# A change to a kernel

A Trainium2 kernel in raw Bass. Each change is traced through the code before it is run; then its result is given, and at the end why.

## The inputs

From the reference program:

~~~python
kernel_name = 'mk_rec_standalone_d1_rec_124048'
_drawn_inputs = setup_inputs
def setup_inputs(seed: int = 0):
    np.random.seed(seed)
    _w = jnp.asarray
    def _rec_inputs():
        import jax
        import jax.numpy as jnp
        _rk = jax.random.key(seed)
        r_inputs = -0.0002422 + 0.999987 * jax.random.normal(jax.random.fold_in(_rk, 1), (16384, 50, 64), jnp.float32)
        r_domain_ids = jax.random.randint(jax.random.fold_in(_rk, 2), (16384,), 1, 9, jnp.int32)
        return r_inputs, r_domain_ids
    r_inputs, r_domain_ids = _rec_inputs()
    def _L0_rec_setup():
        import jax, jax.numpy as jnp
        import numpy as np
        B, F, E, H, D = (8192, 50, 64, 2, 8)
        HD = E // H
        EPS = 1e-06
        key = jax.random.key(seed)
        ks = jax.random.split(key, 8)
        std = 0.05
        inputs = jax.random.normal(ks[0], (B, F, E), jnp.float32)
        domain_ids = jax.random.randint(ks[1], (B,), 1, D + 1)
        W_Query_domains = jax.random.normal(ks[2], (D, E, E), jnp.float32) * std
        W_key = jax.random.normal(ks[3], (E, E), jnp.float32) * std
        W_Value = jax.random.normal(ks[4], (E, E), jnp.float32) * std
        W_Res = jax.random.normal(ks[5], (E, E), jnp.float32) * std
        ln_scale = jax.random.normal(ks[6], (D, E), jnp.float32) * std
        ln_bias = jax.random.normal(ks[7], (D, E), jnp.float32) * std
        return dict(inputs=inputs, domain_ids=domain_ids, W_Query_domains=W_Query_domains, W_key=W_key, W_Value=W_Value, W_Res=W_Res, ln_scale=ln_scale, ln_bias=ln_bias)
    _L0_rec_all = _L0_rec_setup()
    _L0_rec_in = {k: v for k, v in _L0_rec_all.items() if k in ('W_Query_domains', 'W_key', 'W_Value', 'W_Res', 'ln_scale', 'ln_bias', )}
    del _L0_rec_all
    return {
        "r_inputs": r_inputs,
        "r_domain_ids": r_domain_ids,
        "L0_rec_W_Query_domains": _L0_rec_in["W_Query_domains"],
        "L0_rec_W_key": _L0_rec_in["W_key"],
        "L0_rec_W_Value": _L0_rec_in["W_Value"],
        "L0_rec_W_Res": _L0_rec_in["W_Res"],
        "L0_rec_ln_scale": _L0_rec_in["ln_scale"],
        "L0_rec_ln_bias": _L0_rec_in["ln_bias"],
    }
def setup_inputs(seed=0):
    import zlib
    import numpy as np
    out = dict(_drawn_inputs(seed))
    spreads = {}
    factors = {}
    for name, (base, spread) in spreads.items():
        noise = np.random.default_rng([zlib.crc32(name.encode()), seed]).standard_normal(out[name].shape)
        drawn = base * np.exp(spread * noise) if base else spread * noise
        out[name] = jnp.asarray(drawn.astype(out[name].dtype))
    for name, factor in factors.items():
        out[name] = (out[name] * factor).astype(out[name].dtype)
    return out
~~~

## The kernel

This version passes the check below. Parts that the changes do not touch are left out, as marked.

~~~python
from contextlib import ExitStack
import concourse.bass as bass
from concourse import mybir
ALU = mybir.AluOpType
ACT = mybir.ActivationFunctionType
F32 = mybir.dt.float32
I32 = mybir.dt.int32
AX_X = mybir.AxisListType.X
F, E, H, D = 50, 64, 2, 8
HD = E // H
EPS = 1e-6
P = 128
PC = 5
GS = 2 * PC
U = 5
ITS = 5
NP = PC * U * ITS
SB = 2 * NP
FI = F // ITS
TOK = 2 * F
W = PC * TOK
HW_ = W // 2
PIECE = FI * E
RING = 2 * NP
ROUND = float(3 << 22)
LUMPS = [(0, 4), (4, 3), (7, 3)]
BUF3 = [0, 1, 2, 0, 1]
AGO3 = [2, 2, 5, 3, 3]
OHB = 4
GQ = 4
def windows_to_spans(windows):
    edges = sorted({e for w in windows.values() for e in w})
    for lo, hi in zip(edges, edges[1:]):
        on = {n for n, (a, b) in windows.items() if a <= lo and hi <= b}
        if on:
            yield lo, hi, on
def over(eng, windows, body):
    for lo, hi, on in windows_to_spans(windows):
        if hi - lo == 1:
            body(lo, on)
        else:
            with eng.Fori(lo, hi) as t:
                body(t, on)
def ge(eng, sem, value):
    if isinstance(value, int) and value <= 0:
        return
    eng.wait_ge(sem, value)
def build(nc, x, ids, w_q, w_k, w_v, w_res, ln_scale, ln_bias, out):
    B = x.shape[0]
    C = B // P
    NBLK = -(-(B + D * (GS - 1)) // SB)
    SLOTS = NBLK * SB
    NG = SLOTS // GS
    NI = NBLK * ITS
    a_tab = nc.dram_tensor("a_scratch", [D, P, 2 * P], F32, kind="Internal").ap()
    gb_tab = nc.dram_tensor("gb_scratch", [D, 2 * E], F32, kind="Internal").ap()
    x_rows = x.rearrange("b (q f) e -> (b q) (f e)", q=ITS)
    out_rows = out.rearrange("b (q f) e -> (b q) (f e)", q=ITS)
    with ExitStack() as ctx:
        def sb(name, shape, dt=F32):
            return ctx.enter_context(nc.sbuf_tensor(name, shape, dt))
        def sem(name):
            return ctx.enter_context(nc.semaphore(name))
        ps_t, ps_s, ps_pt, ps_v, ps_av, ps_rt, ps_xt, ps_bk = (
            ctx.enter_context(nc.psum_tensor(n, [P, 512], F32))
            for n in ("ps_t", "ps_s", "ps_pt", "ps_v", "ps_av", "ps_rt", "ps_xt", "ps_bk"))
        a_banks = [(ps_av, ps_rt), (ps_xt, ps_bk)]
        ident = sb("ident", [P, P])
        perm_id = sb("perm_id", [P, P])
        wv = sb("wv", [P, E])
        wres = sb("wres", [P, P])
        vmask = sb("vmask", [P, 2])
        mhalf = sb("mhalf", [P, 2 * FI])
        idx_tab = sb("idx_tab", [P, NI * 2], I32)
        dom_tab = sb("dom_tab", [P, NBLK], I32)
        gdom = sb("gdom", [1, NG], I32)
        xin = sb("xin", [P, 2, FI, E])
        xint = sb("xint", [P, FI, 2, E])
        xt = sb("xt", [P, F, RING])
        xbd = sb("xbd", [P, 3, PC, 2, F])
        a_sb = sb("a_sb", [P, U, 2 * P])
        t_sb = sb("t_sb", [P, 3, PC, H, F])
        e_sb = sb("e_sb", [P, U, W])
        pt_sb = sb("pt_sb", [P, 3, W])
        vbd = sb("vbd", [P, U, PC, H, 2, HD])
        rt_sb = sb("rt_sb", [P, U, F, PC])
        yt = sb("yt", [P, F, RING])
        yst = sb("yst", [P, FI, NP])
        r_sb = sb("r_sb", [P, 2, FI, E])
        c_sb = sb("c_sb", [P, 2, FI, E])
        sq_sb = sb("sq_sb", [P, 2, FI, E])
        n_sb = sb("n_sb", [P, 2, FI, E])
        o_sb = sb("o_sb", [P, 2, FI, E])
        gb_sb = sb("gb_sb", [P, 2, E])
        mx = sb("mx", [P, U, 2 * PC])
        sm = sb("sm", [P, U, 2 * PC])
        rc = sb("rc", [P, U, 2 * PC])
        lsum = sb("lsum", [P, 2 * FI])
        lmean = sb("lmean", [P, 2 * FI])
        lsq = sb("lsq", [P, 2 * FI])
        lvar = sb("lvar", [P, 2 * FI])
        rstd = sb("rstd", [P, 2 * FI])
# ... lines 103 to 107 left out
        def scratch(n, parts=P):
            at[0] += n
            assert at[0] <= F * RING
            return ytf[0:parts, at[0] - n:at[0]]
# ... lines 112 to 137 left out
        xtf = xt[:, :, :].rearrange("p f r -> p (f r)")
# ... lines 139 to 141 left out
        o0 = 3 * NG
        wq_in = xtf[0:E, o0:o0 + D * E].rearrange("p (d o) -> p d o", d=D)
        wqt = xtf[0:E, o0 + D * E:o0 + 2 * D * E].rearrange("p (d o) -> p d o", d=D)
        wk_in = xtf[0:E, o0 + 2 * D * E:o0 + 2 * D * E + E]
        wkt = xtf[0:E, o0 + 2 * D * E + E:o0 + 2 * D * E + 2 * E]
        o0 += 2 * D * E + 2 * E
        a_st = xtf[:, o0:o0 + D * 2 * P].rearrange("p (d n) -> p d n", d=D)
        assert o0 + D * 2 * P <= F * RING
        names = """ids_in w_in wk_in_s wvr_in gb_in_s gb_done samp oh_done perm_mm pool_c
            dve_c act_c cnt_ps wt_ps a_ps a_wr setup_pool setup_dve setup_act
            x_in y_in o_out g_in
            t_mm s_mm rt_mm v_mm pt_mm av_mm xt_mm bk_mm
            t_ev rt_ev v_ev e_exp pt_ev xt_ev bk_ev sq_done
            xc_done xbd_done max_done sub_done sum_done rc_done y_add lsum_done lmean_done c_done lsq_done
            lvar_done n_done e_norm rstd_done x_idx_done o_idx_done g_idx_done pool_go gam_done o_done""".split()
        S = {n: sem(n) for n in names}
        a_in = [sem(f"a_in{u}") for u in range(U)]
        block = ctx.enter_context(nc.Block())
        XT, A_LOAD, FRONT, LAG = (0, NI), (4, NI + 4), (5, NI + 5), (6, NI + 6)
        YST, BK, LN, OUT = (10, NI + 10), (11, NI + 11), (12, NI + 12), (13, NI + 13)
        def lagged(on, u, lag):
            return ("lag" if u < lag else "front") in on
        def chunk(t, u, lag=0):
            return (t - 5) * U + (u - lag)
        @block.sync
        def _(sp):
            sp.dma_start(ids_i, ids.rearrange("(p c) -> p c", p=P)).then_inc(S["ids_in"], 16)
            sp.dma_start(wq_in, w_q.rearrange("d e o -> e d o")).then_inc(S["w_in"], 16)
            sp.dma_start(wk_in, w_k).then_inc(S["wk_in_s"], 16)
            sp.wait_ge(S["setup_pool"], 1)
            for s in range(2):
                sp.dma_start(wv[s * E:(s + 1) * E, :], w_v).then_inc(S["wvr_in"], 16)
                for h in range(H):
                    c0 = h * E + s * HD
                    sp.dma_start(wres[s * E:(s + 1) * E, c0:c0 + HD],
                                 w_res[:, h * HD:(h + 1) * HD]).then_inc(S["wvr_in"], 16)
            sp.dma_start(gb_sb[0:D, 0, :], ln_scale).then_inc(S["gb_in_s"], 16)
            sp.dma_start(gb_sb[0:D, 1, :], ln_bias).then_inc(S["gb_in_s"], 16)
            sp.wait_ge(S["gb_in_s"], 32)
            sp.dma_start(gb_tab, gb_sb[0:D, :, :].rearrange("d a e -> d (a e)")).then_inc(S["gb_done"], 16)
            sp.wait_ge(S["setup_act"], 1)
            sp.dma_start(a_tab.rearrange("d p n -> p d n"), a_st).then_inc(S["a_wr"], 16)
            sp.wait_ge(S["a_wr"], 16)
            sp.wait_ge(S["gb_done"], 16)
            sp.wait_ge(S["setup_dve"], 1)
            def body(t, on):
                for u in range(U):
                    if "a" in on:
                        c = (t - 4) * U + u
                        if "a_wait" in on:
                            sp.wait_ge(S["t_mm"], c - U + 1)
                        d = sp.value_load(gdom[0:1, bass.ds(c, 1)], min_val=0, max_val=D - 1)
                        sp.dma_start(a_sb[:, u, :], a_tab[bass.ds(d, 1), :, :].rearrange("a p n -> p (a n)")
                                     ).then_inc(a_in[u], 16)
                    if u == U - 1 and "yst" in on:
                        j = t - 10
                        sp.wait_ge(S["y_add"], NI * U if "late" in on else (t - 5) * U)
                        if "yst_wait" in on:
                            sp.wait_ge(S["bk_mm"], j * 3)
                        sp.dma_start(yst[:, :, :], yt[:, bass.ds(j % ITS * FI, FI),
                                                      bass.ds(j // ITS % 2 * NP, NP)]).then_inc(S["y_in"], 16)
            over(sp, {"first": (0, 1), "a": A_LOAD, "a_wait": (5, NI + 4), "yst_wait": (11, NI + 10), "yst": YST, "late": (NI + 5, NI + 10)}, body)
        @block.gpsimd
        def _(pool):
            n = [0]
            def link(ins):
                n[0] += 1
                ins.then_inc(S["pool_c"], 1)
                pool.wait_ge(S["pool_c"], n[0])
            link(nc.gpsimd.memset(wres[:, :], 0.0))
            nc.gpsimd.memset(xbd[:, :, :, :, :], 0.0).then_inc(S["setup_pool"], 1)
            link(nc.gpsimd.memset(ident[:, :], 0.0))
            link(nc.gpsimd.affine_select(out=ident[:, :], in_=ident[:, :], compare_op=ALU.not_equal, fill=1.0,
# ... lines 215 to 228 left out
            link(nc.gpsimd.memset(mhalf[:, :], -0.5))
            link(nc.gpsimd.memset(xin[:, :, :, :], 0.0))
            link(nc.gpsimd.memset(o_sb[:, :, :, :], 0.0))
            nc.gpsimd.memset(a_st, 0.0).then_inc(S["setup_pool"], 1)
            pool.wait_ge(S["setup_dve"], 2)
            def gather_x(t):
                nc.gpsimd.tensor_copy(x_idx[:, :], idx_tab[:, bass.ds(t * 2, 2)]).then_inc(S["x_idx_done"], 1)
                pool.wait_ge(S["x_idx_done"], t + 1)
                pool.sem_inc(S["pool_go"], 1)
                for s in range(2):
                    pool.indirect_dma_start(
                        xin[:, s, :, :].rearrange("p f e -> p (f e)"), None, x_rows,
                        bass.IndirectOffsetOnAxis(x_idx[:, s:s + 1], 0),
                        bounds_check=B * ITS - 1, oob_is_err=False).then_inc(S["x_in"], 16)
# ... lines 243 to 248 left out
            def body(t, on):
                if "x0" in on:
                    gather_x(0)
                for u in range(U):
                    if lagged(on, u, 2):
                        c, b = chunk(t, u, 2), (u - 2) % U
                        pool.wait_ge(S["rc_done"], c + 1)
                        v = e_sb[0:TOK, b, :].rearrange("p (g j) -> p g j", j=F)
                        r = rc[0:TOK, b, :].rearrange("p (g a) -> p g a", a=1).to_broadcast([TOK, 2 * PC, F])
                        nc.gpsimd.tensor_tensor(v, v, r, ALU.mult).then_inc(S["e_norm"], 1)
                    if "out" in on and u < GQ:
                        k = t - 13
                        g = 2 * FI // GQ
                        nv, ov = (a[0:NP, :, :, :].rearrange("p s f e -> p (s f) e")[:, u * g:(u + 1) * g, :]
                                  for a in (n_sb, o_sb))
                        if u == 0:
                            pool.wait_ge(S["n_done"], k + 1)
                            pool.wait_ge(S["g_in"], (k + 1) * 16)
                        gam, bet = (gb_sb[0:NP, a:a + 1, :].to_broadcast([NP, g, E]) for a in (0, 1))
                        nc.gpsimd.tensor_tensor(nv, nv, gam, ALU.mult).then_inc(S["gam_done"], 1)
                        if u == 0:
                            ge(pool, S["o_out"], k * 32)
                        pool.wait_ge(S["gam_done"], k * GQ + u + 1)
                        nc.gpsimd.tensor_tensor(ov, nv, bet, ALU.add).then_inc(S["o_done"], 1)
                        if u == GQ - 1:
                            nc.gpsimd.tensor_copy(o_idx[:, :], idx_tab[:, bass.ds(k * 2, 2)]
                                                  ).then_inc(S["o_idx_done"], 1)
                            pool.wait_ge(S["o_idx_done"], k + 1)
                            pool.wait_ge(S["o_done"], (k + 1) * GQ)
                            pool.sem_inc(S["pool_go"], 1)
                            for s in range(2):
                                pool.indirect_dma_start(
                                    out_rows, bass.IndirectOffsetOnAxis(o_idx[:, s:s + 1], 0),
                                    o_sb[:, s, :, :].rearrange("p f e -> p (f e)"), None,
                                    bounds_check=B * ITS - 1, oob_is_err=False).then_inc(S["o_out"], 16)
                    if u == 2 and "ln" in on:
                        k = t - 12
                        pool.wait_ge(S["lvar_done"], k + 1)
                        nc.gpsimd.tensor_tensor(rstd[0:NP, :], lvar[0:NP, :], mhalf[0:NP, :], ALU.pow
                                                ).then_inc(S["rstd_done"], 1)
                    if u == 1 and "x" in on:
                        pool.wait_ge(S["xc_done"], t + 1)
                        gather_x(t + 1)
                    if u == U - 1 and "gb" in on:
                        gather_gb(t - 12)
# ... lines 294 to 297 left out
        def _(dve):
            n = [0]
            def link(ins):
                n[0] += 1
                ins.then_inc(S["dve_c"], 1)
                dve.wait_ge(S["dve_c"], n[0])
# ... lines 304 to 351 left out
            def domains(k, a, b, parts):
                src = None
                for d in range(D - 1):
                    dst = (a, b)[d % 2]
                    if d == 0:
                        link(nc.vector.tensor_scalar(dst, k, gend[0:parts, 0:1], None, ALU.is_ge))
                    else:
                        link(nc.vector.scalar_tensor_tensor(out=dst, in0=k, scalar=gend[0:parts, d:d + 1], in1=src,
                                                            op0=ALU.is_ge, op1=ALU.add))
                    src = dst
                return src
            g = domains(ghk, gd1, gd2, 1)
            nc.vector.tensor_copy(gdom[:, :], g).then_inc(S["setup_dve"], 1)
            link(nc.vector.tensor_scalar(pdiv, pcol, 1.0 / PC, -0.5 + 0.5 / PC, ALU.mult, ALU.add))
            link(nc.vector.tensor_scalar(pcol, pdiv, ROUND, None, ALU.add))
            link(nc.vector.tensor_scalar(pdiv, pcol, ROUND, None, ALU.subtract))
# ... lines 368 to 380 left out
            for q in range(ITS):
                link(nc.vector.tensor_scalar(tab[:, :, q, :], pm_f.rearrange("p (n s) -> p n s", s=2), float(ITS),
                                             float(q), ALU.mult, ALU.add))
            nc.vector.tensor_copy(idx_tab[:, :], pm5).then_inc(S["setup_dve"], 1)
            def body(t, on):
                k = t - 12
                for u in range(U):
                    if lagged(on, u, 5):
                        c, b = chunk(t, u, 5), u
                        dve.wait_ge(S["av_mm"], c + 1)
                        dve.wait_ge(S["rt_ev"], c + 1)
# ... lines 392 to 394 left out
                        for h in range(H):
                            r = slice(h * E, (h + 1) * E)
                            av = ps_av[r, 0:W].rearrange("p (q a i) -> p a i q", q=PC, a=H)[:, h, :, :]
                            last = nc.vector.tensor_tensor(yt[r, :, bass.ds(off, PC)], av, rt_sb[r, b, :, :], ALU.add)
                        last.then_inc(S["y_add"], 1)
                    if "front" in on:
                        c, b = chunk(t, u), BUF3[u]
                        if u == 0 and "xt_on" in on:
                            dve.wait_ge(S["xt_ev"], t * 3)
                        ge(dve, S["s_mm"], c - AGO3[u] + 1)
                        ge(dve, S["v_mm"], c - AGO3[u] + 1)
                        off = c % (U * ITS * 2) * PC
                        for s in range(2):
                            r = slice(s * E, (s + 1) * E)
                            last = nc.vector.tensor_copy(xbd[r, b, :, s, :].rearrange("p q f -> p f q"),
                                                         xt[r, :, bass.ds(off, PC)])
                        last.then_inc(S["xbd_done"], 1)
                    if lagged(on, u, 2):
                        c, b = chunk(t, u, 2), (u - 2) % U
                        dve.wait_ge(S["e_exp"], c + 1)
                        ge(dve, S["rc_done"], c - 4)
                        nc.vector.tensor_reduce(out=sm[0:TOK, b, :], in_=e_sb[0:TOK, b, :].rearrange(
                            "p (g j) -> p g j", j=F), axis=AX_X, op=ALU.add).then_inc(S["sum_done"], 1)
                    sv = ps_s[0:TOK, 0:W].rearrange("p (g j) -> p g j", j=F)
# ... lines 419 to 424 left out
                    if lagged(on, u, 2):
                        c, b = chunk(t, u, 2), (u - 2) % U
                        dve.wait_ge(S["sum_done"], c + 1)
                        ge(dve, S["e_norm"], c - 4)
                        nc.vector.reciprocal(rc[0:TOK, b, :], sm[0:TOK, b, :]).then_inc(S["rc_done"], 1)
                    if lagged(on, u, 1):
                        c, b = chunk(t, u, 1), (u - 1) % U
                        dve.wait_ge(S["max_done"], c + 1)
# ... lines 433 to 436 left out
                    if "ln" in on:
                        rv, cv, qv, nv = (a[0:NP, :, :, :].rearrange("p s f e -> p (s f) e")
                                          for a in (r_sb, c_sb, sq_sb, n_sb))
                        def wide(a):
                            return a[0:NP, :].rearrange("p (g a) -> p g a", a=1).to_broadcast([NP, 2 * FI, E])
                        if u == 0:
                            dve.wait_ge(S["bk_ev"], (k + 1) * 3)
                            nc.vector.tensor_reduce(out=lsum[0:NP, :], in_=rv, axis=AX_X, op=ALU.add
                                                    ).then_inc(S["lsum_done"], 1)
                            dve.wait_ge(S["lsum_done"], k + 1)
                            nc.vector.tensor_scalar(lmean[0:NP, :], lsum[0:NP, :], 1.0 / E, None, ALU.mult
                                                    ).then_inc(S["lmean_done"], 1)
                        if u == 1:
                            dve.wait_ge(S["lmean_done"], k + 1)
                            nc.vector.tensor_tensor(cv, rv, wide(lmean), ALU.subtract).then_inc(S["c_done"], 1)
                        if u == 2:
                            dve.wait_ge(S["sq_done"], k + 1)
                            nc.vector.tensor_reduce(out=lsq[0:NP, :], in_=qv, axis=AX_X, op=ALU.add
                                                    ).then_inc(S["lsq_done"], 1)
                            dve.wait_ge(S["lsq_done"], k + 1)
                            nc.vector.tensor_scalar(lvar[0:NP, :], lsq[0:NP, :], 1.0 / E, EPS, ALU.mult, ALU.add
                                                    ).then_inc(S["lvar_done"], 1)
                        if u == 4:
                            dve.wait_ge(S["rstd_done"], k + 1)
# ... lines 461 to 464 left out
        def _(act):
# ... lines 466 to 470 left out
            for d in range(D):
                act.wait_ge(S["a_ps"], d + 1)
                for s in range(2):
                    for h in range(H):
                        r = slice(s * E, (s + 1) * E)
                        last = nc.scalar.activation(a_st[r, d, h * P + s * E:h * P + (s + 1) * E],
                                                    a_banks[d % 2][h][r, 0:E], ACT.Copy)
                last.then_inc(S["act_c"], 1) if d < D - 1 else last.then_inc(S["setup_act"], 1)
            def body(t, on):
                j = t - 11
                for u in range(U):
                    if lagged(on, u, 4):
                        c, b = chunk(t, u, 4), BUF3[(u - 4) % U]
                        act.wait_ge(S["pt_mm"], c + 1)
                        ge(act, S["av_mm"], c - AGO3[(u - 4) % U] + 1)
# ... lines 486 to 509 left out
                    if "xt" in on and 1 <= u <= 3:
                        f0, nf = LUMPS[u - 1]
                        act.wait_ge(S["xt_mm"], t * 3 + u)
                        if "lag" in on and u == 1:
                            act.wait_ge(S["t_mm"], (t - 5) * U)
                            act.wait_ge(S["rt_mm"], (t - 5) * U)
                            act.wait_ge(S["xbd_done"], (t - 5) * U)
                        nc.scalar.activation(
                            xt[:, bass.ds(t % ITS * FI + f0, nf), bass.ds(t // ITS % 2 * NP, NP)],
# ... lines 519 to 526 left out
                            r_sb[0:NP, :, f0:f0 + nf, :],
                            ps_bk[0:NP, 0:nf * P].rearrange("p (f s e) -> p s f e", f=nf, s=2),
                            ACT.Relu).then_inc(S["bk_ev"], 1)
                    if lagged(on, u, 1):
                        c, b = chunk(t, u, 1), (u - 1) % U
                        act.wait_ge(S["sub_done"], c + 1)
                        nc.scalar.activation(e_sb[0:TOK, b, :], e_sb[0:TOK, b, :], ACT.Exp).then_inc(S["e_exp"], 1)
                    if "xt" in on and u == 0:
                        act.wait_ge(S["x_in"], (t + 1) * 32)
                        ge(act, S["xt_mm"], t * 3)
                        nc.scalar.activation(xint[0:NP, :, :, :].rearrange("p f s e -> p s f e"), xin[0:NP, :, :, :],
                                             ACT.Copy).then_inc(S["xc_done"], 1)
                    if "ln" in on and u == 1:
                        k = t - 12
                        act.wait_ge(S["c_done"], k + 1)
                        ge(act, S["lsq_done"], k)
                        nc.scalar.activation(sq_sb[0:NP, :, :, :].rearrange("p s f e -> p (s f e)"),
                                             c_sb[0:NP, :, :, :].rearrange("p s f e -> p (s f e)"), ACT.Square
                                             ).then_inc(S["sq_done"], 1)
            over(act, {"first": (0, 1), "seventh": (6, 7), "xt": XT, "front": FRONT, "lag": LAG, "bk": BK, "ln": LN}, body)
        @block.tensor
        def _(pe):
            pe.wait_ge(S["setup_pool"], 2)
            pe.wait_ge(S["samp"], 1)
            nc.tensor.matmul(ps_s[:, 0:D], upper, tot, start=True, stop=True)
            nc.tensor.matmul(ps_s[:, D:2 * D], ones[:, 0:P], tot, start=True, stop=True).then_inc(S["cnt_ps"], 1)
# ... lines 553 to 566 left out
            nc.tensor.transpose(ps_pt[0:E, 0:E], wk_in, ident[0:E, 0:E]).then_inc(S["wt_ps"], 1)
            pe.wait_ge(S["act_c"], 2)
            for d in range(D):
                if d >= 2:
                    pe.wait_ge(S["act_c"], d + 1)
                for s in range(2):
                    for h in range(H):
                        r = slice(h * HD, (h + 1) * HD)
                        last = nc.tensor.matmul(a_banks[d % 2][h][s * E:(s + 1) * E, 0:E], wqt[r, d, :], wkt[r, :],
                                                start=True, stop=True)
                last.then_inc(S["a_ps"], 1)
            pe.wait_ge(S["wvr_in"], 6 * 16)
            pe.wait_ge(S["setup_act"], 1)
            pe.wait_ge(S["a_wr"], 16)
            def body(t, on):
                j = t - 11
                for u in range(U):
                    if "front" in on:
                        c = chunk(t, u)
                        if u == 0 and "xt_on" in on:
                            pe.wait_ge(S["xt_ev"], t * 3)
                        off = c % (U * ITS * 2) * PC
                        pe.wait_ge(a_in[u], (t - 4) * 16)
                        ge(pe, S["t_ev"], c)
                        for h in range(H):
                            last = nc.tensor.matmul(ps_t[:, h * HW_:(h + 1) * HW_], a_sb[:, u, h * P:(h + 1) * P],
                                                    xt[:, :, bass.ds(off, PC)].rearrange("p f q -> p q f"),
                                                    start=True, stop=True)
                        last.then_inc(S["t_mm"], 1)
                    if lagged(on, u, 1):
                        c, b = chunk(t, u, 1), BUF3[(u - 1) % U]
                        pe.wait_ge(S["t_ev"], c + 1)
                        pe.wait_ge(S["xbd_done"], c + 1)
# ... lines 600 to 611 left out
                                                    xbd[:, b, q, :, :].rearrange("p s j -> p (s j)"), wv[:, :],
                                                    start=True, stop=True)
                        last.then_inc(S["v_mm"], 1)
                    if "front" in on:
                        c = chunk(t, u)
                        ge(pe, S["rt_ev"], c)
                        nc.tensor.matmul(ps_rt[:, 0:HW_], wres[:, :], xt[:, :, bass.ds(off, PC)],
                                         start=True, stop=True).then_inc(S["rt_mm"], 1)
                    if "xt" in on and 1 <= u <= 3:
                        f0, nf = LUMPS[u - 1]
                        if u == 1:
# ... lines 623 to 653 left out
                                vbd[0:TOK, b, q, :, :, :].rearrange("p h s d -> p (h s d)"),
                                pt_sb[0:TOK, BUF3[b], q * TOK:(q + 1) * TOK], start=True, stop=True)
                        last.then_inc(S["av_mm"], 1)
            over(pe, {"first": (0, 1), "seventh": (6, 7), "xt": XT, "front": FRONT, "lag": LAG, "bk": BK, "xt_on": (0, NI + 1)}, body)
_ARGS = [("r_inputs", "x"), ("r_domain_ids", "ids"), ("L0_rec_W_Query_domains", "w_q"), ("L0_rec_W_key", "w_k"),
         ("L0_rec_W_Value", "w_v"), ("L0_rec_W_Res", "w_res"), ("L0_rec_ln_scale", "ln_scale"),
         ("L0_rec_ln_bias", "ln_bias")]
def kernel(**inputs):
# ... lines 662 to 666 left out
    for name, short in _ARGS:
        a = np.ascontiguousarray(inputs[name])
        arrays[f"in_{short}"] = a
        args[short] = nc.dram_tensor(f"in_{short}", a.shape, mybir.dt.from_np(a.dtype), kind="ExternalInput").ap()
    shape = arrays["in_x"].shape
    args["out"] = nc.dram_tensor("out_y", shape, F32, kind="ExternalOutput").ap()
# ... lines 673 to 676 left out
~~~

## The check

Each version is built for the chip and then run in the instruction-level simulator with its race detector on. The run must end, and the outputs must be finite and agree with the reference within bounds. A version can fail by a data race, a semaphore race, a deadlock, NaN or inf, wrong values, a read of memory that it has not written, or a refusal by the build. The simulator fills memory that was never written with NaN and refuses most reads of bytes that still belong to an earlier tile.

## Change 1, to the kernel above

~~~diff
--- before.py
+++ after.py
@@ -4,6 +4,7 @@
 ALU = mybir.AluOpType
 ACT = mybir.ActivationFunctionType
 F32 = mybir.dt.float32
+F32R = mybir.dt.float32r
 I32 = mybir.dt.int32
 AX_X = mybir.AxisListType.X
 F, E, H, D = 50, 64, 2, 8
@@ -26,6 +27,8 @@
 LUMPS = [(0, 4), (4, 3), (7, 3)]
 BUF3 = [0, 1, 2, 0, 1]
 AGO3 = [2, 2, 5, 3, 3]
+NB3 = [2, 2, 1]
+PARTS = [(0, 1), (1, 0), (0, 0)]
 OHB = 4
 GQ = 4
 def windows_to_spans(windows):
@@ -52,7 +55,6 @@
     SLOTS = NBLK * SB
     NG = SLOTS // GS
     NI = NBLK * ITS
-    a_tab = nc.dram_tensor("a_scratch", [D, P, 2 * P], F32, kind="Internal").ap()
     gb_tab = nc.dram_tensor("gb_scratch", [D, 2 * E], F32, kind="Internal").ap()
     x_rows = x.rearrange("b (q f) e -> (b q) (f e)", q=ITS)
     out_rows = out.rearrange("b (q f) e -> (b q) (f e)", q=ITS)
@@ -68,19 +70,22 @@
         ident = sb("ident", [P, P])
         perm_id = sb("perm_id", [P, P])
         wv = sb("wv", [P, E])
-        wres = sb("wres", [P, P])
+        a_tab = sb("a_tab", [P, D, 2, H, E], F32R)
+        wres = sb("wres", [P, 2, P], F32R)
         vmask = sb("vmask", [P, 2])
-        mhalf = sb("mhalf", [P, 2 * FI])
+        mhalf = sb("mhalf", [P, 1])
         idx_tab = sb("idx_tab", [P, NI * 2], I32)
         dom_tab = sb("dom_tab", [P, NBLK], I32)
-        gdom = sb("gdom", [1, NG], I32)
         xin = sb("xin", [P, 2, FI, E])
         xint = sb("xint", [P, FI, 2, E])
         xt = sb("xt", [P, F, RING])
         xbd = sb("xbd", [P, 3, PC, 2, F])
-        a_sb = sb("a_sb", [P, U, 2 * P])
+        xh = sb("xh", [P, F, PC], F32R)
+        xl = sb("xl", [P, F, PC], F32R)
+        a_sb = sb("a_sb", [P, 3, 2, H, 2, E], F32R)
         t_sb = sb("t_sb", [P, 3, PC, H, F])
         e_sb = sb("e_sb", [P, U, W])
+        gdom = e_sb[P - 1:P, :, :].rearrange("p u w -> p (u w)")[:, 0:NG].bitcast(I32)
         pt_sb = sb("pt_sb", [P, 3, W])
         vbd = sb("vbd", [P, U, PC, H, 2, HD])
         rt_sb = sb("rt_sb", [P, U, F, PC])
@@ -94,9 +99,7 @@
         gb_sb = sb("gb_sb", [P, 2, E])
         mx = sb("mx", [P, U, 2 * PC])
         sm = sb("sm", [P, U, 2 * PC])
-        rc = sb("rc", [P, U, 2 * PC])
         lsum = sb("lsum", [P, 2 * FI])
-        lmean = sb("lmean", [P, 2 * FI])
         lsq = sb("lsq", [P, 2 * FI])
         lvar = sb("lvar", [P, 2 * FI])
         rstd = sb("rstd", [P, 2 * FI])
@@ -145,17 +148,20 @@
         wk_in = xtf[0:E, o0 + 2 * D * E:o0 + 2 * D * E + E]
         wkt = xtf[0:E, o0 + 2 * D * E + E:o0 + 2 * D * E + 2 * E]
         o0 += 2 * D * E + 2 * E
-        a_st = xtf[:, o0:o0 + D * 2 * P].rearrange("p (d n) -> p d n", d=D)
-        assert o0 + D * 2 * P <= F * RING
-        names = """ids_in w_in wk_in_s wvr_in gb_in_s gb_done samp oh_done perm_mm pool_c
-            dve_c act_c cnt_ps wt_ps a_ps a_wr setup_pool setup_dve setup_act
+        a_f32 = xtf[:, o0:o0 + D * H * E].rearrange("p (d h e) -> p d h e", d=D, h=H)
+        o0 += D * H * E
+        wres_f32 = xtf[:, o0:o0 + P]
+        gdom_f = xtf[0:1, o0 + P:o0 + P + NG].bitcast(I32)
+        assert TOK < P and NG <= U * W and o0 + P + NG <= F * RING
+        names = """ids_in w_in wk_in_s wvr_in gb_in_s gb_done gdom_in samp oh_done perm_mm pool_c
+            dve_c act_c cnt_ps wt_ps a_ps setup_pool setup_dve setup_act
             x_in y_in o_out g_in
             t_mm s_mm rt_mm v_mm pt_mm av_mm xt_mm bk_mm
             t_ev rt_ev v_ev e_exp pt_ev xt_ev bk_ev sq_done
-            xc_done xbd_done max_done sub_done sum_done rc_done y_add lsum_done lmean_done c_done lsq_done
+            xc_done xbd_done xh_done xl_done max_done sub_done sum_done rc_done y_add lsum_done c_done lsq_done
             lvar_done n_done e_norm rstd_done x_idx_done o_idx_done g_idx_done pool_go gam_done o_done""".split()
         S = {n: sem(n) for n in names}
-        a_in = [sem(f"a_in{u}") for u in range(U)]
+        a_in = [sem(f"a_in{b}") for b in range(3)]
         block = ctx.enter_context(nc.Block())
         XT, A_LOAD, FRONT, LAG = (0, NI), (4, NI + 4), (5, NI + 5), (6, NI + 6)
         YST, BK, LN, OUT = (10, NI + 10), (11, NI + 11), (12, NI + 12), (13, NI + 13)
@@ -173,26 +179,32 @@
                 sp.dma_start(wv[s * E:(s + 1) * E, :], w_v).then_inc(S["wvr_in"], 16)
                 for h in range(H):
                     c0 = h * E + s * HD
-                    sp.dma_start(wres[s * E:(s + 1) * E, c0:c0 + HD],
+                    sp.dma_start(wres_f32[s * E:(s + 1) * E, c0:c0 + HD],
                                  w_res[:, h * HD:(h + 1) * HD]).then_inc(S["wvr_in"], 16)
             sp.dma_start(gb_sb[0:D, 0, :], ln_scale).then_inc(S["gb_in_s"], 16)
             sp.dma_start(gb_sb[0:D, 1, :], ln_bias).then_inc(S["gb_in_s"], 16)
             sp.wait_ge(S["gb_in_s"], 32)
             sp.dma_start(gb_tab, gb_sb[0:D, :, :].rearrange("d a e -> d (a e)")).then_inc(S["gb_done"], 16)
-            sp.wait_ge(S["setup_act"], 1)
-            sp.dma_start(a_tab.rearrange("d p n -> p d n"), a_st).then_inc(S["a_wr"], 16)
-            sp.wait_ge(S["a_wr"], 16)
             sp.wait_ge(S["gb_done"], 16)
             sp.wait_ge(S["setup_dve"], 1)
+            sp.dma_start(gdom, gdom_f).then_inc(S["gdom_in"], 16)
+            sp.wait_ge(S["gdom_in"], 16)
+            sp.wait_ge(S["setup_pool"], 2)
+            sp.wait_ge(S["setup_dve"], 3)
             def body(t, on):
                 for u in range(U):
                     if "a" in on:
-                        c = (t - 4) * U + u
+                        c, b = (t - 4) * U + u, BUF3[u]
                         if "a_wait" in on:
-                            sp.wait_ge(S["t_mm"], c - U + 1)
+                            sp.wait_ge(S["t_mm"], c - AGO3[u] + 1)
+                        elif u >= AGO3[u]:
+                            sp.wait_ge(S["t_mm"], u - AGO3[u] + 1)
                         d = sp.value_load(gdom[0:1, bass.ds(c, 1)], min_val=0, max_val=D - 1)
-                        sp.dma_start(a_sb[:, u, :], a_tab[bass.ds(d, 1), :, :].rearrange("a p n -> p (a n)")
-                                     ).then_inc(a_in[u], 16)
+                        for s in range(2):
+                            r = slice(s * E, (s + 1) * E)
+                            sp.dma_start(a_sb[r, b, :, :, s, :].bitcast(F32),
+                                         a_tab[r, bass.ds(d, 1), :, :, :].rearrange("p a l h e -> p (a l) h e").bitcast(F32)
+                                         ).then_inc(a_in[b], 16)
                     if u == U - 1 and "yst" in on:
                         j = t - 10
                         sp.wait_ge(S["y_add"], NI * U if "late" in on else (t - 5) * U)
@@ -208,7 +220,7 @@
                 n[0] += 1
                 ins.then_inc(S["pool_c"], 1)
                 pool.wait_ge(S["pool_c"], n[0])
-            link(nc.gpsimd.memset(wres[:, :], 0.0))
+            link(nc.gpsimd.memset(wres_f32, 0.0))
             nc.gpsimd.memset(xbd[:, :, :, :, :], 0.0).then_inc(S["setup_pool"], 1)
             link(nc.gpsimd.memset(ident[:, :], 0.0))
             link(nc.gpsimd.affine_select(out=ident[:, :], in_=ident[:, :], compare_op=ALU.not_equal, fill=1.0,
@@ -229,7 +241,7 @@
             link(nc.gpsimd.memset(mhalf[:, :], -0.5))
             link(nc.gpsimd.memset(xin[:, :, :, :], 0.0))
             link(nc.gpsimd.memset(o_sb[:, :, :, :], 0.0))
-            nc.gpsimd.memset(a_st, 0.0).then_inc(S["setup_pool"], 1)
+            nc.gpsimd.memset(a_sb[:, :, :, :, :, :].bitcast(F32), 0.0).then_inc(S["setup_pool"], 1)
             pool.wait_ge(S["setup_dve"], 2)
             def gather_x(t):
                 nc.gpsimd.tensor_copy(x_idx[:, :], idx_tab[:, bass.ds(t * 2, 2)]).then_inc(S["x_idx_done"], 1)
@@ -254,7 +266,7 @@
                         c, b = chunk(t, u, 2), (u - 2) % U
                         pool.wait_ge(S["rc_done"], c + 1)
                         v = e_sb[0:TOK, b, :].rearrange("p (g j) -> p g j", j=F)
-                        r = rc[0:TOK, b, :].rearrange("p (g a) -> p g a", a=1).to_broadcast([TOK, 2 * PC, F])
+                        r = sm[0:TOK, b, :].rearrange("p (g a) -> p g a", a=1).to_broadcast([TOK, 2 * PC, F])
                         nc.gpsimd.tensor_tensor(v, v, r, ALU.mult).then_inc(S["e_norm"], 1)
                     if "out" in on and u < GQ:
                         k = t - 13
@@ -284,7 +296,7 @@
                     if u == 2 and "ln" in on:
                         k = t - 12
                         pool.wait_ge(S["lvar_done"], k + 1)
-                        nc.gpsimd.tensor_tensor(rstd[0:NP, :], lvar[0:NP, :], mhalf[0:NP, :], ALU.pow
+                        nc.gpsimd.tensor_tensor(rstd[0:NP, :], lvar[0:NP, :], mhalf[0:NP, :].to_broadcast([NP, 2 * FI]), ALU.pow
                                                 ).then_inc(S["rstd_done"], 1)
                     if u == 1 and "x" in on:
                         pool.wait_ge(S["xc_done"], t + 1)
@@ -361,7 +373,7 @@
                     src = dst
                 return src
             g = domains(ghk, gd1, gd2, 1)
-            nc.vector.tensor_copy(gdom[:, :], g).then_inc(S["setup_dve"], 1)
+            nc.vector.tensor_copy(gdom_f, g).then_inc(S["setup_dve"], 1)
             link(nc.vector.tensor_scalar(pdiv, pcol, 1.0 / PC, -0.5 + 0.5 / PC, ALU.mult, ALU.add))
             link(nc.vector.tensor_scalar(pcol, pdiv, ROUND, None, ALU.add))
             link(nc.vector.tensor_scalar(pdiv, pcol, ROUND, None, ALU.subtract))
@@ -382,9 +394,20 @@
                 link(nc.vector.tensor_scalar(tab[:, :, q, :], pm_f.rearrange("p (n s) -> p n s", s=2), float(ITS),
                                              float(q), ALU.mult, ALU.add))
             nc.vector.tensor_copy(idx_tab[:, :], pm5).then_inc(S["setup_dve"], 1)
+            dve.wait_ge(S["setup_act"], 1)
+            link(nc.vector.tensor_tensor(a_tab[:, :, 1, :, :], a_f32, a_tab[:, :, 0, :, :].bitcast(F32), ALU.subtract))
+            nc.vector.tensor_tensor(wres[:, 1, :], wres_f32, wres[:, 0, :].bitcast(F32), ALU.subtract
+                                    ).then_inc(S["setup_dve"], 1)
             def body(t, on):
                 k = t - 12
                 for u in range(U):
+                    if "front" in on:
+                        c = chunk(t, u)
+                        off = c % (U * ITS * 2) * PC
+                        dve.wait_ge(S["xh_done"], c + 1)
+                        ge(dve, S["rt_mm"], c)
+                        nc.vector.tensor_tensor(xl[:, :, :], xt[:, :, bass.ds(off, PC)], xh[:, :, :].bitcast(F32),
+                                                ALU.subtract).then_inc(S["xl_done"], 1)
                     if lagged(on, u, 5):
                         c, b = chunk(t, u, 5), u
                         dve.wait_ge(S["av_mm"], c + 1)
@@ -412,7 +435,7 @@
                     if lagged(on, u, 2):
                         c, b = chunk(t, u, 2), (u - 2) % U
                         dve.wait_ge(S["e_exp"], c + 1)
-                        ge(dve, S["rc_done"], c - 4)
+                        ge(dve, S["e_norm"], c - 4)
                         nc.vector.tensor_reduce(out=sm[0:TOK, b, :], in_=e_sb[0:TOK, b, :].rearrange(
                             "p (g j) -> p g j", j=F), axis=AX_X, op=ALU.add).then_inc(S["sum_done"], 1)
                     sv = ps_s[0:TOK, 0:W].rearrange("p (g j) -> p g j", j=F)
@@ -425,8 +448,7 @@
                     if lagged(on, u, 2):
                         c, b = chunk(t, u, 2), (u - 2) % U
                         dve.wait_ge(S["sum_done"], c + 1)
-                        ge(dve, S["e_norm"], c - 4)
-                        nc.vector.reciprocal(rc[0:TOK, b, :], sm[0:TOK, b, :]).then_inc(S["rc_done"], 1)
+                        nc.vector.reciprocal(sm[0:TOK, b, :], sm[0:TOK, b, :]).then_inc(S["rc_done"], 1)
                     if lagged(on, u, 1):
                         c, b = chunk(t, u, 1), (u - 1) % U
                         dve.wait_ge(S["max_done"], c + 1)
@@ -443,18 +465,16 @@
                             dve.wait_ge(S["bk_ev"], (k + 1) * 3)
                             nc.vector.tensor_reduce(out=lsum[0:NP, :], in_=rv, axis=AX_X, op=ALU.add
                                                     ).then_inc(S["lsum_done"], 1)
+                        if u == 1:
                             dve.wait_ge(S["lsum_done"], k + 1)
-                            nc.vector.tensor_scalar(lmean[0:NP, :], lsum[0:NP, :], 1.0 / E, None, ALU.mult
-                                                    ).then_inc(S["lmean_done"], 1)
-                        if u == 1:
-                            dve.wait_ge(S["lmean_done"], k + 1)
-                            nc.vector.tensor_tensor(cv, rv, wide(lmean), ALU.subtract).then_inc(S["c_done"], 1)
+                            nc.vector.scalar_tensor_tensor(out=cv, in0=rv, scalar=float(E), in1=wide(lsum), op0=ALU.mult,
+                                                           op1=ALU.subtract).then_inc(S["c_done"], 1)
                         if u == 2:
                             dve.wait_ge(S["sq_done"], k + 1)
                             nc.vector.tensor_reduce(out=lsq[0:NP, :], in_=qv, axis=AX_X, op=ALU.add
                                                     ).then_inc(S["lsq_done"], 1)
                             dve.wait_ge(S["lsq_done"], k + 1)
-                            nc.vector.tensor_scalar(lvar[0:NP, :], lsq[0:NP, :], 1.0 / E, EPS, ALU.mult, ALU.add
+                            nc.vector.tensor_scalar(lvar[0:NP, :], lsq[0:NP, :], 1.0 / E, EPS * E * E, ALU.mult, ALU.add
                                                     ).then_inc(S["lvar_done"], 1)
                         if u == 4:
                             dve.wait_ge(S["rstd_done"], k + 1)
@@ -473,12 +493,39 @@
                 for s in range(2):
                     for h in range(H):
                         r = slice(s * E, (s + 1) * E)
-                        last = nc.scalar.activation(a_st[r, d, h * P + s * E:h * P + (s + 1) * E],
-                                                    a_banks[d % 2][h][r, 0:E], ACT.Copy)
-                last.then_inc(S["act_c"], 1) if d < D - 1 else last.then_inc(S["setup_act"], 1)
+                        last = nc.scalar.activation(a_f32[r, d, h, :], a_banks[d % 2][h][r, 0:E], ACT.Copy)
+                last.then_inc(S["act_c"], 1)
+            act.wait_ge(S["act_c"], 2 + D)
+            act.wait_ge(S["wvr_in"], 6 * 16)
+            nc.scalar.activation(a_tab[:, :, 0, :, :], a_f32, ACT.Copy)
+            nc.scalar.activation(wres[:, 0, :], wres_f32, ACT.Copy).then_inc(S["setup_act"], 1)
+            act.wait_ge(S["setup_dve"], 3)
             def body(t, on):
                 j = t - 11
                 for u in range(U):
+                    if "front" in on:
+                        c = chunk(t, u)
+                        off = c % (U * ITS * 2) * PC
+                        if u == 0 and "xt_on" in on:
+                            act.wait_ge(S["xt_ev"], t * 3)
+                        ge(act, S["rt_mm"], c)
+                        nc.scalar.activation(xh[:, :, :], xt[:, :, bass.ds(off, PC)], ACT.Copy).then_inc(S["xh_done"], 1)
+                    if lagged(on, u, 2):
+                        c, b = chunk(t, u, 2), (u - 2) % U
+                        act.wait_ge(S["sub_done"], c + 1)
+                        nc.scalar.activation(e_sb[0:TOK, b, :], e_sb[0:TOK, b, :], ACT.Exp).then_inc(S["e_exp"], 1)
+                    if "xt" in on and u == 1:
+                        act.wait_ge(S["x_in"], (t + 1) * 32)
+                        ge(act, S["xt_mm"], t * 3)
+                        nc.scalar.activation(xint[0:NP, :, :, :].rearrange("p f s e -> p s f e"), xin[0:NP, :, :, :],
+                                             ACT.Copy).then_inc(S["xc_done"], 1)
+                    if "ln" in on and u == 2:
+                        k = t - 12
+                        act.wait_ge(S["c_done"], k + 1)
+                        ge(act, S["lsq_done"], k)
+                        nc.scalar.activation(sq_sb[0:NP, :, :, :].rearrange("p s f e -> p (s f e)"),
+                                             c_sb[0:NP, :, :, :].rearrange("p s f e -> p (s f e)"), ACT.Square
+                                             ).then_inc(S["sq_done"], 1)
                     if lagged(on, u, 4):
                         c, b = chunk(t, u, 4), BUF3[(u - 4) % U]
                         act.wait_ge(S["pt_mm"], c + 1)
@@ -511,8 +558,8 @@
                         f0, nf = LUMPS[u - 1]
                         act.wait_ge(S["xt_mm"], t * 3 + u)
                         if "lag" in on and u == 1:
-                            act.wait_ge(S["t_mm"], (t - 5) * U)
-                            act.wait_ge(S["rt_mm"], (t - 5) * U)
+                            act.wait_ge(S["xh_done"], (t - 5) * U)
+                            act.wait_ge(S["xl_done"], (t - 5) * U)
                             act.wait_ge(S["xbd_done"], (t - 5) * U)
                         nc.scalar.activation(
                             xt[:, bass.ds(t % ITS * FI + f0, nf), bass.ds(t // ITS % 2 * NP, NP)],
@@ -527,23 +574,7 @@
                             r_sb[0:NP, :, f0:f0 + nf, :],
                             ps_bk[0:NP, 0:nf * P].rearrange("p (f s e) -> p s f e", f=nf, s=2),
                             ACT.Relu).then_inc(S["bk_ev"], 1)
-                    if lagged(on, u, 1):
-                        c, b = chunk(t, u, 1), (u - 1) % U
-                        act.wait_ge(S["sub_done"], c + 1)
-                        nc.scalar.activation(e_sb[0:TOK, b, :], e_sb[0:TOK, b, :], ACT.Exp).then_inc(S["e_exp"], 1)
-                    if "xt" in on and u == 0:
-                        act.wait_ge(S["x_in"], (t + 1) * 32)
-                        ge(act, S["xt_mm"], t * 3)
-                        nc.scalar.activation(xint[0:NP, :, :, :].rearrange("p f s e -> p s f e"), xin[0:NP, :, :, :],
-                                             ACT.Copy).then_inc(S["xc_done"], 1)
-                    if "ln" in on and u == 1:
-                        k = t - 12
-                        act.wait_ge(S["c_done"], k + 1)
-                        ge(act, S["lsq_done"], k)
-                        nc.scalar.activation(sq_sb[0:NP, :, :, :].rearrange("p s f e -> p (s f e)"),
-                                             c_sb[0:NP, :, :, :].rearrange("p s f e -> p (s f e)"), ACT.Square
-                                             ).then_inc(S["sq_done"], 1)
-            over(act, {"first": (0, 1), "seventh": (6, 7), "xt": XT, "front": FRONT, "lag": LAG, "bk": BK, "ln": LN}, body)
+            over(act, {"first": (0, 1), "seventh": (6, 7), "xt": XT, "front": FRONT, "lag": LAG, "bk": BK, "ln": LN, "xt_on": (0, NI + 1)}, body)
         @block.tensor
         def _(pe):
             pe.wait_ge(S["setup_pool"], 2)
@@ -575,24 +606,30 @@
                         last = nc.tensor.matmul(a_banks[d % 2][h][s * E:(s + 1) * E, 0:E], wqt[r, d, :], wkt[r, :],
                                                 start=True, stop=True)
                 last.then_inc(S["a_ps"], 1)
-            pe.wait_ge(S["wvr_in"], 6 * 16)
-            pe.wait_ge(S["setup_act"], 1)
-            pe.wait_ge(S["a_wr"], 16)
+            pe.wait_ge(S["setup_dve"], 3)
             def body(t, on):
                 j = t - 11
                 for u in range(U):
                     if "front" in on:
                         c = chunk(t, u)
-                        if u == 0 and "xt_on" in on:
-                            pe.wait_ge(S["xt_ev"], t * 3)
-                        off = c % (U * ITS * 2) * PC
-                        pe.wait_ge(a_in[u], (t - 4) * 16)
+                        b = BUF3[u]
+                        pe.wait_ge(S["xh_done"], c + 1)
+                        pe.wait_ge(S["xl_done"], c + 1)
+                        pe.wait_ge(a_in[b], ((t - 5) * NB3[b] + BUF3[:u + 1].count(b)) * 32)
                         ge(pe, S["t_ev"], c)
                         for h in range(H):
-                            last = nc.tensor.matmul(ps_t[:, h * HW_:(h + 1) * HW_], a_sb[:, u, h * P:(h + 1) * P],
-                                                    xt[:, :, bass.ds(off, PC)].rearrange("p f q -> p q f"),
-                                                    start=True, stop=True)
+                            for i, (al, xp) in enumerate(PARTS):
+                                last = nc.tensor.matmul(ps_t[:, h * HW_:(h + 1) * HW_],
+                                                        a_sb[:, b, al, h, :, :].rearrange("p s e -> p (s e)"),
+                                                        (xh, xl)[xp][:, :, :].rearrange("p f q -> p q f"),
+                                                        start=i == 0, stop=i == len(PARTS) - 1)
                         last.then_inc(S["t_mm"], 1)
+                        ge(pe, S["rt_ev"], c)
+                        for i, (al, xp) in enumerate(PARTS):
+                            last = nc.tensor.matmul(ps_rt[:, 0:HW_], wres[:, al, :],
+                                                    (xh, xl)[xp][:, :, :].rearrange("p f q -> p (f q)"),
+                                                    start=i == 0, stop=i == len(PARTS) - 1)
+                        last.then_inc(S["rt_mm"], 1)
                     if lagged(on, u, 1):
                         c, b = chunk(t, u, 1), BUF3[(u - 1) % U]
                         pe.wait_ge(S["t_ev"], c + 1)
@@ -612,11 +649,6 @@
                                                     xbd[:, b, q, :, :].rearrange("p s j -> p (s j)"), wv[:, :],
                                                     start=True, stop=True)
                         last.then_inc(S["v_mm"], 1)
-                    if "front" in on:
-                        c = chunk(t, u)
-                        ge(pe, S["rt_ev"], c)
-                        nc.tensor.matmul(ps_rt[:, 0:HW_], wres[:, :], xt[:, :, bass.ds(off, PC)],
-                                         start=True, stop=True).then_inc(S["rt_mm"], 1)
                     if "xt" in on and 1 <= u <= 3:
                         f0, nf = LUMPS[u - 1]
                         if u == 1:
@@ -654,7 +686,7 @@
                                 vbd[0:TOK, b, q, :, :, :].rearrange("p h s d -> p (h s d)"),
                                 pt_sb[0:TOK, BUF3[b], q * TOK:(q + 1) * TOK], start=True, stop=True)
                         last.then_inc(S["av_mm"], 1)
-            over(pe, {"first": (0, 1), "seventh": (6, 7), "xt": XT, "front": FRONT, "lag": LAG, "bk": BK, "xt_on": (0, NI + 1)}, body)
+            over(pe, {"first": (0, 1), "seventh": (6, 7), "xt": XT, "front": FRONT, "lag": LAG, "bk": BK}, body)
 _ARGS = [("r_inputs", "x"), ("r_domain_ids", "ids"), ("L0_rec_W_Query_domains", "w_q"), ("L0_rec_W_key", "w_k"),
          ("L0_rec_W_Value", "w_v"), ("L0_rec_W_Res", "w_res"), ("L0_rec_ln_scale", "ln_scale"),
          ("L0_rec_ln_bias", "ln_bias")]
~~~

### Trace

1. Hunks in order.
- Constants: `F32R`, `NB3 = [2, 2, 1]`, `PARTS`.
- Buffers: the DRAM `a_tab` becomes SBUF `[P, D, 2, H, E]`. `wres` gains two parts, `mhalf` shrinks to one column, and `xh` and `xl` are new. `a_sb` gets 3 slots, `gdom` becomes row 127 of `e_sb`, and `rc` and `lmean` go.
- Staging inside `xt`: `a_f32`, `wres_f32`, `gdom_f`. Semaphores: `gdom_in`, `xh_done`, `xl_done` come, `a_wr` and `lmean_done` go, `a_in` has 3.
- SP: the `a_wr` DMA is removed, a `gdom` DMA is added, and there are two A loads per chunk.
- Pool: memset targets, `sm` for `rc`, broadcast `mhalf`.
- DVE: the low parts in setup, `xl`, in-place reciprocal, layer norm scaled by E.
- ACT: `a_tab` and `wres` high parts, `xh`; exp, `xint` and the square move.
- PE: three setup waits become `setup_dve` 3; three-part matmuls; `rt` moves earlier.

2. Sizes. B = 16384, so NBLK = ceil(16456/250) = 66, NG = 1650 and NI = 330. `NG <= U * W` is 1650 <= 2500. For the staging, o0 = 4950 + 1024 + 128 = 6102. Then `a_f32` is 6102..7126, `wres_f32` is 7126..7254 and `gdom_f` is 7254..8904 on partition 0, under F * RING = 12500. The assert holds.

3. SBUF bytes per partition of the printed buffers: `xin`, `xint` 10240; `xt`, `yt` 100000; `xbd`, `t_sb`, `pt_sb` 18000; `xh`, `xl` 2000; `a_sb` 6144; `e_sb` 10000; `vbd` 12800; `rt_sb`, `yst` 10000; five norm buffers 25600; `a_tab` 8192; `idx_tab`, `dom_tab` 2904; `ident`, `perm_id`, `wv`, `wres` 2304; `gb_sb` 512; small ones about 732. The sum is about 209,428. The Trainium skill's SBUF page gives about 208 KiB usable, 212,992 bytes. About 3.5 KB remains for the buffers in lines 103 to 107, which are left out; no overflow shows.

4. A slots. Does a load overwrite a slot still being read? Chunk u=3 uses slot 0 and waits `t_mm >= c - 2`, so chunk c-3 (u=0, slot 0) is finished. u=0 waits for chunk c-2 (u=3, slot 0); u=1 for c-2 (u=4); u=4 for c-3; u=2 for c-5. At t=4 the `elif` gives u=3 `t_mm >= 1` and u=4 `t_mm >= 2`, the correct owners. Each load posts 32. At t=5, u=3, PE waits `(0*2 + 2) * 32` = 64 on `a_in[0]`; at t=6, u=0, it waits 96. The third load cannot start before the second is consumed, so these totals are unambiguous.

5. Does the tighter SP wait lock against `yst`? At trip t, u=4, SP needs `t_mm >= 5(t-4)+2`, reached by PE at trip t+1, u=1. Only then is `y_in` for j = t-10 issued, used by the bk stage of trip t+1. If bk on PE began at u=0 this would be a cycle. Those PE lines are left out; at u=1 or later, after the front matmuls, there is none. The point stays open.

6. `xh` and `xl`. ACT writes `xh` after `rt_mm >= c`; PE issues chunk c-1's `t` then its `rt` matmuls, and the skill's TensorE page says matmuls complete in program order, so both readers are done. DVE waits `xh_done` c+1 and `rt_mm` c. PE waits both counts c+1. ACT's `xt_ev >= t * 3` is satisfied by its own three evictions per earlier trip. DVE inherits that order through `xh_done`.

7. Reuse of `xt`. ACT at trip t, u=1 waits `xh_done`, `xl_done` and `xbd_done` at `(t - 5) * U`. Block 0 is read in trips 5..9 and rewritten at trip 10, whose wait is 25 = all of block 0. The steady state closes.

8. Moved ACT work. Exp lags 2: at u it needs `sub_done` from DVE's u-1, and DVE's reduce at u follows it. `xint` at u=1 precedes the `xt` eviction of u=1 and feeds Pool's u=1 wait `xc_done >= t + 1`. The square at u=2 needs `c_done` from DVE u=1, and DVE waits `sq_done` at the end of u=2. No printed cycle.

9. Softmax and norm. The reduce into `sm` waits `e_norm >= c - 4`, so chunk c-5's Pool read is finished; the reciprocal waits `sum_done`. For the norm, c = 64r - sum = 64(r - mean), `lsq/64 + EPS*64*64` = 4096(var + eps), and the -0.5 power gives 1/64 of the old factor. The normalised product is unchanged.

10. Three-part product: Ah·xh + Ah·xl + Al·xh drops only Al·xl. Each head's group starts and stops before the next begins in the bank, so clearing bits harms no open sum. `a_sb`'s off-diagonal zeros come from the memset, and SP waits `setup_pool` 2 before any load.

11. Setup staging. `xt` doubles as staging until ACT evicts into it from t=0. Who finishes with each piece first? `a_f32` and `wres_f32` are read by ACT and DVE, and `act.wait_ge(S["setup_dve"], 3)` stands before ACT's loop. These close.

12. `gdom_f` is read by `sp.dma_start(gdom, gdom_f).then_inc(S["gdom_in"], 16)`. The only wait on `gdom_in` is SP's own; the semaphore is new, so no unchanged left-out line can name it. What does SP raise after that wait? Its loop does nothing until t=4, where it raises `a_in`, first awaited by PE at t=5.

13. When does ACT overwrite those bytes? At t=2, u=3, `LUMPS[2] = (7, 3)` writes f = 27..29, columns 0..124. For f=29 that is flat 7250..7374, which on partition 0 meets `gdom_f` from 7254. At t=3, f = 30..35 meets it again, up to 8874.

14. Does anything order the DMA's read before the t=2 write? ACT waits `setup_dve` 3 and `xt_mm`; the `lag` waits begin at t=6. Right before its loop PE waits `setup_dve` 3 only. DVE raises 3 after `setup_act`, without a wait on `gdom_in`. Pool's `gather_x` starts from `setup_dve` 2. None descends from `gdom_in`. Before the change SP's staging DMA was covered by `pe.wait_ge(S["a_wr"], 16)`, which reached ACT through `xt_mm`. That wait is removed and no successor covers `gdom`. The skill's DMA page says a completed DMA is known only through its semaphore, so SP issuing it early orders nothing.

15. Weighing. The printed order lacks any edge between the `gdom_f` read and ACT's `xt` writes at t=2 and t=3. Timing would probably let the DMA finish first, so values may well be right, but the detector judges ordering. The unseen bk position (step 5) and the small SBUF margin (step 3) rank below this. The forecast is a data race on `xt` between the `gdom` DMA and ACT's eviction.

Verdict before the run: it fails with a data race (chance of passing: 15 in 100).

### Result

The version failed with a data race.

~~~text
RaceCondition: Single-core race (core 0)
WRITE(xt) without proper synchronization with prior op READ(xt) that updates gdom_in to 16, but this WRITE only waited on gdom_in >= 0. The prior op is SDMA packets on HWDGE queue of SP (qSPDynamicHW) engines 0,1,2,3,4,5,6,7,8,9,10,11,12,13,14 (#12 on engine 0).
Prior Instruction I-68 :  SP DMACopy wait:S[setup_dve]>=1 out=[dt.int32@e_sb_set+317500:[[2500, 1], [110, 15], [1, 110]]] in=[dt.int32@xt_set+7254:[[12500, 1], [110, 15], [1, 110]]] queue=qSPDynamicHW mode=Copy oob_is_err=True cce_op=AluOpType.bypass single_packet=False ant_dge_precooked=False  update:S[gdom_in]+=16
Current Instruction I-2753 : ACT Activation out=[dt.float32@xt_set:R[Activation_tmp_2751][[12500, 128], [250, 3], [1, 125]]] in=[dt.float32@ps_xt_set:[[512, 128], [1, 375]], 0, 1, 0] func=ActivationFunctionType.Copy  update:S[xt_ev]++1
~~~

## Trying a fix

Steps 12 to 14 found this fault. I-68 is the `gdom` DMA, reading 15 × 110 elements from `xt` offset 7254; I-2753 is ACT's three-row, 125-column eviction. ACT has waited only for `gdom_in >= 0`, so it needs a wait for 16.

~~~diff
--- before.py
+++ after.py
@@ -501,4 +501,5 @@
             nc.scalar.activation(wres[:, 0, :], wres_f32, ACT.Copy).then_inc(S["setup_act"], 1)
             act.wait_ge(S["setup_dve"], 3)
+            act.wait_ge(S["gdom_in"], 16)
             def body(t, on):
                 j = t - 11
~~~

ACT is the only printed engine that evicts into `xt`, and its loop now starts after all 16 increments of the one DMA on `gdom_in`. SP reaches that DMA through `gb_done` and `setup_dve` 1, neither of which needs ACT's loop, so no cycle arises from printed lines. No buffer or semaphore is added. The unseen bk position and the reordered ACT work could still hide a second fault; these weigh less than the closed edge. Chance of passing: 86 in 100.

The patched version passed the check.

The run passed, which confirms that ordering ACT's evictions behind the copy is enough for the check; the patched version was not run on a chip. The patch cures the fault. The wait stands before ACT's loop while the first overlap is at t=2, so it gives up overlapping the copy with ACT's trips 0 and 1. That `setup_dve` 1 does not need ACT's loop rested partly on left-out lines; the pass bears it out.

## Why change 1 failed

The rule is the one that step 14 rests on: a wait for the full count on a DMA's own semaphore shows that it is finished with its source. Before the change DVE filled `gdom` directly, with `nc.vector.tensor_copy(gdom[:, :], g)`, so no DMA read it out of `xt`. On a chip a late copy would take activations for domain ids; how likely that is was not measured.

The trace in hindsight. Steps 12, 13 and 14 decided it, and they hold on a recount: the sole waiter, the overlap, which begins at 7254 in row f=29 and ends at 8874 in row f=35, and the missing edge. Step 5 (position of the bk stage on PE) and step 3 (buffers of lines 103 to 107) rested on left-out lines. The patched version keeps both the SP waits and the printed buffers, so its pass settles those doubts for the check.

To carry over. When setup data staged inside a buffer the main loop will fill is moved out by a DMA, check that the engine that first refills those bytes waits, directly or through a chain, on that DMA's completion semaphore; a wait that shows only that the DMA was issued does not serve.
